# Second-projection products moved to the spare columns of the attention-product banks, with the tensor, scalar and vector queues reordered around them

A Trainium2 kernel in raw Bass, reviewed for correctness before it was run.

## The reference

~~~python
import numpy as np
import jax
import jax.numpy as jnp
def _softmax(x, axis=-1):
    return jax.nn.softmax(x, axis=axis)
def _gelu(x):
    return jax.nn.gelu(x, approximate=True)
def _silu(x):
    return jax.nn.silu(x)
def _sigmoid(x):
    return jax.nn.sigmoid(x)
def _layernorm(x, axis=-1, eps=1e-05):
    m = jnp.mean(x, axis=axis, keepdims=True)
    v = jnp.var(x, axis=axis, keepdims=True)
    return (x - m) / jnp.sqrt(v + eps)
def _scatter_add(tgt, idx, src, axis=0):
    return tgt.at[idx].add(src)
def _segment_sum(src, seg, n):
    return jax.ops.segment_sum(src, seg, n)
kernel_name = 'mk_conv_preact_d2_conv_nchw256_r4_9e6244'
def setup_inputs(seed: int=0):
    np.random.seed(seed)
    _w = jnp.asarray
    def _rec_inputs():
        import jax
        import jax.numpy as jnp
        _gk = jax.random.key(seed)
        x = -0.000125 + 0.9999 * jax.random.normal(jax.random.fold_in(_gk, 1), (2, 64, 64, 64), jnp.float32)
        return x
    x = _rec_inputs()
    def _L0_conv_setup():
        import jax, jax.numpy as jnp
        import numpy as np
        B, N, D = (2, 64, 64)
        key = jax.random.key(seed)
        ks = jax.random.split(key, 9)
        s = 1.0 / np.sqrt(D)
        return {'pair_repr': jax.random.normal(ks[0], (B, N, N, D), dtype=jnp.float32), 'Wa': jax.random.uniform(ks[1], (D, D), jnp.float32, -s, s), 'ba': jax.random.uniform(ks[2], (D,), jnp.float32, -s, s), 'Wb': jax.random.uniform(ks[3], (D, D), jnp.float32, -s, s), 'bb': jax.random.uniform(ks[4], (D,), jnp.float32, -s, s), 'Wg': jax.random.uniform(ks[5], (D, D), jnp.float32, -s, s), 'bg': jax.random.uniform(ks[6], (D,), jnp.float32, -s, s), 'Wo': jax.random.uniform(ks[7], (D, D), jnp.float32, -s, s), 'bo': jax.random.uniform(ks[8], (D,), jnp.float32, -s, s)}
    _L0_conv_all = _L0_conv_setup()
    _L0_conv_in = {k: v for k, v in _L0_conv_all.items() if k in ('Wa', 'ba', 'Wb', 'bb', 'Wg', 'bg', 'Wo', 'bo')}
    del _L0_conv_all
    def _L1_conv_setup():
        import jax, jax.numpy as jnp
        import numpy as np
        from jax import lax
        B, C, H, W = (8, 64, 32, 32)
        KS = 4
        key = jax.random.key(seed)
        x = jax.random.normal(key, (B, C, H, W), dtype=jnp.float32)
        k1 = jnp.array([1.0, 3.0, 3.0, 1.0], dtype=jnp.float32)
        k2 = jnp.outer(k1, k1)
        k2 = k2 / k2.sum() * 4.0
        filt = jnp.broadcast_to(k2[None, None, :, :], (C, 1, KS, KS)).astype(jnp.float32)
        return {'x': x, 'filt': filt}
    _L1_conv_all = _L1_conv_setup()
    _L1_conv_in = {k: v for k, v in _L1_conv_all.items() if k in ('filt',)}
    del _L1_conv_all
    return {'x': x, 'L0_conv_Wa': _L0_conv_in['Wa'], 'L0_conv_ba': _L0_conv_in['ba'], 'L0_conv_Wb': _L0_conv_in['Wb'], 'L0_conv_bb': _L0_conv_in['bb'], 'L0_conv_Wg': _L0_conv_in['Wg'], 'L0_conv_bg': _L0_conv_in['bg'], 'L0_conv_Wo': _L0_conv_in['Wo'], 'L0_conv_bo': _L0_conv_in['bo'], 'L1_conv_filt': _L1_conv_in['filt']}
def reference(x, L0_conv_Wa, L0_conv_ba, L0_conv_Wb, L0_conv_bb, L0_conv_Wg, L0_conv_bg, L0_conv_Wo, L0_conv_bo, L1_conv_filt):
    import jax
    import jax.numpy as jnp
    def _L0_conv_ref(pair_repr, Wa, ba, Wb, bb, Wg, bg, Wo, bo):
        import jax, jax.numpy as jnp
        import numpy as np
        B, N, D = (2, 64, 64)
        a = pair_repr @ Wa + ba
        b = pair_repr @ Wb + bb
        g = jax.nn.sigmoid(pair_repr @ Wg + bg)
        ab = jnp.einsum('bijk,bikl->bijl', a, b)
        return g * ab @ Wo + bo
    def _L1_conv_ref(x, filt):
        import jax, jax.numpy as jnp
        import numpy as np
        from jax import lax
        B, C, H, W = (8, 64, 32, 32)
        KS = 4
        k = filt.shape[-1]
        c = x.shape[1]
        pad = k - 2
        p0 = (pad + 1) // 2
        p1 = pad // 2
        return lax.conv_general_dilated(x, filt, window_strides=(2, 2), padding=((p0, p1 + 1), (p0, p1 + 1)), lhs_dilation=(2, 2), dimension_numbers=('NCHW', 'OIHW', 'NCHW'), feature_group_count=c)
    def _gn(v, G=32, eps=1e-05):
        B_, C_, H_, W_ = v.shape
        g = v.reshape(B_, G, C_ // G, H_, W_)
        m = jnp.mean(g, axis=(2, 3, 4), keepdims=True)
        s = jnp.var(g, axis=(2, 3, 4), keepdims=True)
        return ((g - m) / jnp.sqrt(s + eps)).reshape(v.shape)
    def _ln_c(v, eps=1e-06):
        m = jnp.mean(v, axis=1, keepdims=True)
        s = jnp.var(v, axis=1, keepdims=True)
        return (v - m) / jnp.sqrt(s + eps)
    def _ln_t(v, eps=1e-05):
        m = jnp.mean(v, axis=-1, keepdims=True)
        s = jnp.var(v, axis=-1, keepdims=True)
        return (v - m) / jnp.sqrt(s + eps)
    def _to_tokens(v):
        B_, C_, H_, W_ = v.shape
        return v.reshape(B_, C_, H_ * W_).transpose(0, 2, 1)
    def _from_tokens(t, like):
        B_, C_, H_, W_ = like.shape
        return t.transpose(0, 2, 1).reshape(B_, C_, H_, W_)
    x = x + _L0_conv_ref(_gn(x), L0_conv_Wa, L0_conv_ba, L0_conv_Wb, L0_conv_bb, L0_conv_Wg, L0_conv_bg, L0_conv_Wo, L0_conv_bo)
    x = x + _L1_conv_ref(_gn(x), L1_conv_filt)
    return x
_drawn_inputs = setup_inputs
def setup_inputs(seed=0):
    import zlib
    import numpy as np
    out = dict(_drawn_inputs(seed))
    spreads = {}
    factors = {}
    for name, (base, spread) in spreads.items():
        noise = np.random.default_rng([zlib.crc32(name.encode()), seed]).standard_normal(out[name].shape)
        drawn = base * np.exp(spread * noise) if base else spread * noise
        out[name] = jnp.asarray(drawn.astype(out[name].dtype))
    for name, factor in factors.items():
        out[name] = (out[name] * factor).astype(out[name].dtype)
    return out
~~~

## The kernel before

This version failed with a data race:

~~~text
PsumBankConflict: PSUM bank conflict (core 0): PE WRITE(ps_ot) and the earlier DVE READ(ps_ot) both use PSUM bank 5, partitions 0-31, and nothing orders them: the earlier instruction is DVE instruction #17 and engine PE is only synchronized with DVE instructions through #16. Two engines may not access one 2048-byte PSUM bank within the same 32-partition quadrant at the same time, reads included and whether or not their bytes overlap (here partitions 0-127 on DVE and 0-63 on PE): the bank is one single-ported RAM per partition and the hardware does not arbitrate. On trn2 the NEFF runs to completion and NRT reports TRAINIUM_NC_ERROR_TYPE_PSUM_COLLISION (NRT_EXEC_COMPLETED_WITH_ERR, code 1004), a colliding read can return corrupted data and a colliding Activation or DVE write is mostly dropped; measured for every pairing of a PE write, an Activation read or write and a DVE read or write in one block, clean across quadrants and across banks. Order the two with a semaphore wait, or put them on different banks. (neuron-cc's scheduler fences such pairs, in a pass concourse does not run; Tile serializes the accesses to each PSUM bank.)
Prior Instruction I-351 : DVE TensorCopy out=[dt.float32@rt_set+544:[[4096, 128], [64, 8], [1, 32]]] in=[dt.float32@ps_ot_set+576:[[1024, 128], [8, 8], [128, 4], [1, 8]]]  update:S[rt0_dve]++1
[cut]
~~~

~~~python
import numpy as np
import concourse.bass as bass
from concourse import mybir
from contextlib import ExitStack
WAVES = 4
ROWS = 8
CH = 4
TAPS = 16
def place():
    p = np.arange(128)
    return p // 8, p % 8
def mask_columns():
    p = np.arange(128)
    c, q = place()
    average = (c[:, None] // 2 == c[None, :] // 2) / 16.0
    above = (p[:, None] == p[None, :] + 1) & (q[None, :] != 7)
    bottom = average * (q == 7)[None, :]
    return [m.astype(np.float32) for m in (average, np.eye(128), above, bottom)]
def parameter_columns(Wa, ba, Wb, bb, Wg, bg, Wo, bo, filt):
    order = (8 * np.arange(8)[None, :] + np.arange(8)[:, None]).reshape(64)
    wa = np.concatenate([Wa[:, order]] * 2, axis=0)
    wg, wb, wo = (np.concatenate([m] * 2, axis=0) for m in (Wg, Wb, Wo))
    cols = np.tile(np.stack([ba[order], bg], axis=1), (2, 1))
    rows = np.tile(np.concatenate([bb, bo])[None, :], (128, 1))
    channel = 16 * np.arange(WAVES)[None, :] + place()[0][:, None]
    taps = filt.reshape(64, TAPS)[channel].reshape(128, WAVES * TAPS)
    return [wa, wg, wb, wo, cols, rows, taps]
def preact_pair_mix_blur(nc, x, params, out):
    fp32 = mybir.dt.float32
    ALU = mybir.AluOpType
    ACT = mybir.ActivationFunctionType
    B, C, H, D = x.shape
    UNITS = 2 * WAVES
    LAST = WAVES - 1
    EPS = 1e-5
    def slab_view(image, w, b):
        return image[b, 16 * w:16 * w + 16, :, :].rearrange("c (q r) d -> (c q) (r d)", r=ROWS)
    ctx = ExitStack()
    with ctx:
        def sb(name, shape):
            return ctx.enter_context(nc.sbuf_tensor(name, shape, fp32))
        def pb(name, shape):
            return ctx.enter_context(nc.psum_tensor(name, shape, fp32))
        def sem(name):
            return ctx.enter_context(nc.semaphore(name))
        par = sb("par", [128, params.shape[1]])
        ends = np.cumsum([0, 128, 128, 128, 128, 64, 64, 64, 64, 2, 2 * D, WAVES * TAPS]).tolist()
        average, ident, above, bottom, W_A, W_G, W_B, W_O, bcol, brow, ftap = (
            par[:, a:b] for a, b in zip(ends, ends[1:]))
        MASKS = ends[2]
        bb = brow[:, 0:D].rearrange("p (b n d) -> p b n d", b=1, n=1)
        bo = brow[:, D:2 * D].rearrange("p (n d) -> p n d", n=1)
        ftap = ftap.rearrange("p (w a b) -> p w a b", w=WAVES, a=4)
        xs = sb("xs", [128, WAVES, 2, ROWS, D])
        gn = sb("gn", [128, WAVES, ROWS, 2, D])
        xb = sb("xb", [128, WAVES, 2, ROWS, D])
        rt = sb("rt", [128, WAVES, ROWS * 128])
        at = sb("at", [128, 2, 2, CH, D])
        bsb = sb("bsb", [128, 2, 2, CH, D])
        gate = sb("gate", [128, 2, 2, 256])
        zt = sb("zt", [128, WAVES, ROWS * 128])
        x1 = sb("x1", [128, WAVES, 2, ROWS + 1, D + 1])
        x1b = sb("x1b", [128, ROWS, D])
        y = sb("y", [128, WAVES, 2, ROWS, D])
        prod = sb("prod", [128, 2, 2, ROWS, D])
        part = sb("part", [128, 2, WAVES, 2, 6])
        mv = sb("mv", [128, 2, WAVES, 2, 2])
        minus = sb("minus", [128, 2, 2, WAVES, 2])
        nmu = minus[:, :, 0, :, :]
        dev = sb("dev", [128, 2, WAVES, 2])
        square = sb("square", [128, 2, WAVES, 2])
        veps = sb("veps", [128, 2, WAVES, 2])
        rstd = sb("rstd", [128, 2, WAVES, 2])
        coef = sb("coef", [128, WAVES, 2, 5])
        terms = sb("terms", [128, WAVES, 2, 5])
        beta = coef[:, :, :, 4]
        taps = terms[:, :, 0, 0:4]
        tsum = sb("tsum", [128, WAVES])
        diag = sb("diag", [128, 4, 128])
        half = sb("half", [128, 4])
        warm = sb("warm", [128, 1])
        zeros = sb("zeros", [128, 128])
        ps_ag = pb("ps_ag", [128, 2, 512])
        ps_ab = pb("ps_ab", [128, 2, 512])
        ps_ot = pb("ps_ot", [128, 2, 512])
        ps_f = pb("ps_f", [128, 512])
        ps_s = pb("ps_s", [128, 512])
        last_acc = ps_ab[:, 1, :].rearrange("p (r d) -> p r d", d=D)
        MEANS, SQUARES, COPY = 0, 16, 24
        def below(w):
            return (ps_ot[:, 0, 0:2 * D] if w == LAST else ps_f[:, 0:2 * D]).rearrange("p (b d) -> p b d", b=2)
        masks_in, params_in = sem("masks_in"), sem("params_in")
        xs_in = [[sem(f"xs_in{w}_{b}") for b in range(2)] for w in range(WAVES)]
        stored = sem("stored")
        half_set, zeros_set = sem("half_set"), sem("zeros_set")
        dve_step, pool_step = sem("dve_step"), sem("pool_step")
        to_stat, stat_done, veps_ready = sem("to_stat"), sem("stat_done"), sem("veps_ready")
        minus_ready = sem("minus_ready")
        rstd_done, gn0_ready, gn_ready, xb_ready = sem("rstd_done"), sem("gn0_ready"), sem("gn_ready"), sem("xb_ready")
        t_done, rt_ready, rt0_dve = sem("t_done"), sem("rt_ready"), sem("rt0_dve")
        a_done, at_ready = sem("a_done"), sem("at_ready")
        b_done, bsb_ready = sem("b_done"), sem("bsb_ready")
        g_done, gate_ready = sem("g_done"), sem("gate_ready")
        ab_done, zt_ready = sem("ab_done"), sem("zt_ready")
        o_done, x1_ready = sem("o_done"), sem("x1_ready")
        taps_ready, diag_ready, nt_ready = sem("taps_ready"), sem("diag_ready"), sem("nt_ready")
        pad_ready, halo_done, halo_ready = sem("pad_ready"), sem("halo_done"), sem("halo_ready")
        coef_ready, prod_ready = sem("coef_ready"), sem("prod_ready")
        base0_ready, base1_ready = sem("base0_ready"), sem("base1_ready")
        right_ready = sem("right_ready")
        add_done, y_dve = sem("add_done"), sem("y_dve")
        last_base, last_sum, last_shift = sem("last_base"), sem("last_sum"), sem("last_shift")
        block = ctx.enter_context(nc.Block())
        XJOBS = [range(0, 1), range(1, 2), range(2, 4)]
        X1JOB = len(XJOBS)
        def nth(job, step):
            return 2 * job + step + 1
        def job_of(tile, job):
            k, ws = (0, XJOBS[job]) if job < X1JOB else (1, range(job - X1JOB, job - X1JOB + 1))
            cols = tile[:, k, ws.start:ws.stop]
            return cols.rearrange("p w b -> p (w b)") if len(cols.shape) == 3 else cols.rearrange("p w b s -> p (w b) s")
        def both_of(job):
            k, ws = (0, XJOBS[job]) if job < X1JOB else (1, range(job - X1JOB, job - X1JOB + 1))
            return minus[:, k, :, ws.start:ws.stop, :].rearrange("p s w b -> p s (w b)")
        def columns(job):
            return 2 * len(XJOBS[job]) if job < X1JOB else 2
        def unit_of(wave, n):
            return wave.rearrange("p (r t n x) -> p n t r x", r=ROWS, t=2, n=2)[:, n]
        def by_row(half):
            return half.rearrange("p t (r x) -> p t r x", r=ROWS)
        def rows_of(wave, n):
            return wave.rearrange("p (i r q) -> p i r q", r=ROWS, q=8)[:, :, 4 * n:4 * n + 4, :]
        def by_image(bank):
            return bank.rearrange("p (r i q) -> p i r q", r=4, q=8)
        @block.sync
        def _(sp):
            def load(w, b):
                sp.dma_start(xs[:, w, b, :, :].rearrange("p r d -> p (r d)"),
                             slab_view(x, w, b)).then_inc(xs_in[w][b], 16)
            load(0, 0)
            load(0, 1)
            sp.dma_start(par[:, 0:MASKS], params[:, 0:MASKS]).then_inc(masks_in, 16)
            sp.dma_start(par[:, MASKS:], params[:, MASKS:]).then_inc(params_in, 16)
            for w in range(1, WAVES):
                for b in range(2):
                    load(w, b)
            def store(w, b):
                sp.dma_start(slab_view(out, w, b),
                             y[:, w, b, :, :].rearrange("p r d -> p (r d)")).then_inc(stored, 16)
            for w in range(LAST):
                for b in range(2):
                    sp.wait_ge(add_done, 2 * w + b + 1)
                    store(w, b)
            for b in range(2):
                sp.wait_ge(y_dve, b + 1)
                store(LAST, b)
            sp.wait_ge(stored, 16 * 2 * WAVES)
        @block.gpsimd
        def _(pool):
            own_steps = [0]
            def link(ins):
                own_steps[0] += 1
                ins.then_inc(pool_step, 1)
                pool.wait_ge(pool_step, own_steps[0])
            def inverse_root(job):
                pool.wait_ge(veps_ready, job + 1)
                nc.gpsimd.tensor_tensor(job_of(rstd, job), job_of(veps, job), half[:, 0:columns(job)],
                                        ALU.pow).then_inc(rstd_done, 1)
            def filter_coefs(w):
                inverse_root(X1JOB + w)
                pool.wait_ge(rstd_done, X1JOB + w + 1)
                pool.wait_ge(nt_ready, w + 1)
                last = nc.gpsimd.tensor_tensor(
                    coef[:, w, :, :], terms[:, w, :, :],
                    rstd[:, 1, w, :].rearrange("p (b o) -> p b o", o=1).broadcast_to([128, 2, 5]), ALU.mult)
                if w < LAST:
                    link(last)
                    last = nc.gpsimd.tensor_scalar(coef[:, w, :, 0], coef[:, w, :, 0], 1.0, 1.0, ALU.add, ALU.mult)
                last.then_inc(coef_ready, 1)
            def filter_base(w):
                pool.wait_ge(coef_ready, w + 1)
                nc.gpsimd.tensor_scalar(y[:, w, 0, :, :], x1[:, w, 0, 0:ROWS, 0:D], coef[:, w, 0, 0:1], beta[:, w, 0:1],
                                        ALU.mult, ALU.add).then_inc(base0_ready, 1)
            def normalise(w):
                for b in range(2):
                    last = nc.gpsimd.tensor_scalar(gn[:, w, :, b, :], xs[:, w, b, :, :], nmu[:, 0, w, b:b + 1],
                                                   rstd[:, 0, w, b:b + 1], ALU.add, ALU.mult)
                last.then_inc(gn_ready, 1)
            def add_bo(w):
                for b in range(2):
                    pool.wait_ge(xs_in[w][b], 16)
                    nc.gpsimd.tensor_tensor(xb[:, w, b, :, :], xs[:, w, b, :, :],
                                            bo.broadcast_to([128, ROWS, D]), ALU.add).then_inc(xb_ready, 1)
            def add_product(w, b, k):
                n = 2 * w + b
                pool.wait_ge(prod_ready, 2 * n + k + 1)
                return nc.gpsimd.tensor_tensor(y[:, w, b, :, :], y[:, w, b, :, :], prod[:, n % 2, k, :, :], ALU.add)
            def add_products(w, b):
                pool.wait_ge(right_ready, 2 * w + b + 1)
                link(add_product(w, b, 0))
                add_product(w, b, 1).then_inc(add_done, 1)
            nc.gpsimd.memset(half[:], -0.5).then_inc(half_set, 1)
            pool.wait_ge(half_set, 1)
            inverse_root(0)
            pool.wait_ge(params_in, 16)
            pool.wait_ge(gn0_ready, 2)
            add_bo(0)
            inverse_root(1)
            pool.wait_ge(rstd_done, 2)
            normalise(1)
            add_bo(1)
            pool.wait_ge(taps_ready, 1)
            for k in range(4):
                last = nc.gpsimd.tensor_scalar(diag[:, k, :], ident, taps[:, LAST, k:k + 1], 0.0, ALU.mult, ALU.add)
            last.then_inc(diag_ready, 1)
            add_bo(2)
            inverse_root(2)
            pool.wait_ge(rstd_done, 3)
            normalise(2)
            normalise(3)
            add_bo(3)
            filter_coefs(0)
            filter_base(0)
            add_products(0, 0)
            add_products(0, 1)
            filter_coefs(1)
            filter_base(1)
            add_products(1, 0)
            add_products(1, 1)
            filter_coefs(2)
            filter_base(2)
            filter_coefs(LAST)
            add_products(2, 0)
            pool.wait_ge(right_ready, 6)
            add_product(2, 1, 0).then_inc(add_done, 1)
        @block.scalar
        def _(act):
            act.wait_ge(half_set, 1)
            nc.scalar.activation(warm[:], half[:, 0:1], ACT.Sigmoid)
            def transposed_out(w, n):
                act.wait_ge(t_done, 2 * w + n + 1)
                nc.scalar.activation(rows_of(rt[:, w, :], n), by_image(ps_ot[:, n, :]), ACT.Copy).then_inc(rt_ready, 1)
            def a_out(g):
                act.wait_ge(a_done, g + 1)
                if g >= 2:
                    act.wait_ge(ab_done, g - 1)
                nc.scalar.activation(at[:, g % 2, :, :, :].rearrange("p b c j -> p b (c j)"), ps_ag[:, :, 0:256],
                                     ACT.Identity, bias=bcol[:, 0:1]).then_inc(at_ready, 1)
            def gate_out(g):
                act.wait_ge(g_done, g + 1)
                if g >= 2:
                    act.wait_ge(zt_ready, g - 1)
                nc.scalar.activation(gate[:, g % 2, :, :], ps_ag[:, :, 256:512], ACT.Sigmoid, bias=bcol[:, 1:2]).then_inc(gate_ready, 1)
            def halo_out(w):
                act.wait_ge(halo_done, w + 1)
                nc.scalar.activation(x1[:, w, :, ROWS, 0:D], below(w), ACT.Copy).then_inc(halo_ready, 1)
                act.wait_ge(minus_ready, X1JOB + w + 1)
                nc.scalar.activation(x1[:, w, :, :, D],
                                     nmu[:, 1, w, :].rearrange("p (b r) -> p b r", r=1).broadcast_to([128, 2, ROWS + 1]),
                                     ACT.Copy, scale=-1.0).then_inc(pad_ready, 1)
                nc.scalar.activation(terms[:, w, :, 4], nmu[:, 1, w, :], ACT.Copy,
                                     scale=tsum[:, w:w + 1]).then_inc(nt_ready, 1)
            def filter_base1(w):
                act.wait_ge(coef_ready, w + 1)
                if w >= 1:
                    act.wait_ge(right_ready, 2 * w)
                nc.scalar.activation(ps_f[:].rearrange("p (r d) -> p r d", d=D), x1[:, w, 1, 0:ROWS, 0:D], ACT.Identity,
                                     bias=beta[:, w, 1:2], scale=coef[:, w, 1, 0:1]).then_inc(base1_ready, 1)
            def filter_product(w, b, k):
                n = 2 * w + b
                act.wait_ge(coef_ready, w + 1)
                act.wait_ge(halo_ready, w + 1)
                if n >= 2:
                    act.wait_ge(add_done, n - 1)
                nc.scalar.activation(prod[:, n % 2, k, :, :], x1[:, w, b, 1:ROWS + 1, k:D + k], ACT.Copy,
                                     scale=coef[:, w, b, k + 2:k + 3]).then_inc(prod_ready, 1)
            transposed_out(0, 0)
            act.wait_ge(params_in, 16)
            for g in range(UNITS):
                w, n = divmod(g, 2)
                a_out(g)
                if n == 0:
                    if w >= 2:
                        halo_out(w - 2)
                    gate_out(g)
                    if w >= 2:
                        filter_product(w - 2, 0, 0)
                else:
                    if w >= 2:
                        filter_product(w - 2, 0, 1)
                    if w + 1 < WAVES:
                        transposed_out(w + 1, 0)
                        transposed_out(w + 1, 1)
                    gate_out(g)
                    if w >= 2:
                        filter_base1(w - 2)
                        filter_product(w - 2, 1, 0)
                        filter_product(w - 2, 1, 1)
            halo_out(LAST - 1)
            act.wait_ge(x1_ready, 2 * LAST + 1)
            nc.scalar.activation(last_acc, x1[:, LAST, 0, 0:ROWS, 0:D], ACT.Copy,
                                 scale=taps[:, LAST, 0:1]).then_inc(last_base, 1)
            filter_product(LAST - 1, 0, 0)
            filter_product(LAST - 1, 0, 1)
            halo_out(LAST)
            filter_base1(LAST - 1)
            act.wait_ge(nt_ready, WAVES)
            act.wait_ge(add_done, 2 * LAST - 2)
            nc.scalar.activation(prod[:, 1, 1, :, :], x1[:, LAST, 0, 1:ROWS + 1, 0:D], ACT.Identity,
                                 bias=terms[:, LAST, 0, 4:5], scale=taps[:, LAST, 2:3]).then_inc(last_shift, 1)
            filter_product(LAST - 1, 1, 0)
            act.wait_ge(coef_ready, WAVES)
            nc.scalar.activation(x1b[:], x1[:, LAST, 1, 0:ROWS, 0:D], ACT.Identity,
                                 bias=beta[:, LAST, 1:2]).then_inc(last_base, 1)
        @block.vector
        def _(dve):
            steps = [0]
            def link(ins):
                steps[0] += 1
                ins.then_inc(dve_step, 1)
                dve.wait_ge(dve_step, steps[0])
            def x_part(w, b):
                dve.wait_ge(xs_in[w][b], 16)
                return nc.vector.bn_stats(part[:, 0, w, b, :], xs[:, w, b, :, :].rearrange("p r d -> p (r d)"))
            def x1_part(w, b):
                dve.wait_ge(x1_ready, 2 * w + b + 1)
                ins = nc.vector.bn_stats(part[:, 1, w, b, :], x1[:, w, b, 0:ROWS, 0:D])
                if b == 1:
                    link(ins)
            def aggregate(job):
                for n in range(columns(job)):
                    last = nc.vector.bn_aggr(job_of(mv, job)[:, n, :], job_of(part, job)[:, n, :])
                last.then_inc(to_stat, 1)
            def deviation(job):
                n = columns(job)
                mean = ps_s[:, MEANS:MEANS + n]
                dve.wait_ge(stat_done, nth(job, 0))
                nc.vector.tensor_scalar(both_of(job), ps_s[:, MEANS:MEANS + 16].rearrange("p (s n) -> p s n", s=2)[:, :, 0:n],
                                        -1.0, None, ALU.mult).then_inc(minus_ready, 1)
                nc.vector.tensor_tensor(job_of(dev, job), job_of(mv, job)[:, :, 0], mean, ALU.subtract)
                link(nc.vector.tensor_tensor(ps_s[:, COPY:COPY + n], job_of(mv, job)[:, :, 0], mean, ALU.subtract))
                nc.vector.tensor_tensor(job_of(square, job), job_of(dev, job), ps_s[:, COPY:COPY + n],
                                        ALU.mult).then_inc(to_stat, 1)
            def variance(job):
                n = columns(job)
                dve.wait_ge(stat_done, nth(job, 1))
                nc.vector.scalar_tensor_tensor(job_of(veps, job), ps_s[:, SQUARES:SQUARES + n], EPS, both_of(job)[:, 1, :],
                                               ALU.add, ALU.subtract).then_inc(veps_ready, 1)
            def b_out(g):
                dve.wait_ge(b_done, g + 1)
                if g >= 2:
                    dve.wait_ge(ab_done, g - 1)
                nc.vector.tensor_tensor(
                    bsb[:, g % 2, :, :, :],
                    ps_ot[:, :, 0:256].rearrange("p b (c l) -> p b c l", l=D),
                    bb.broadcast_to([128, 2, CH, D]), ALU.add).then_inc(bsb_ready, 1)
            def z_out(g):
                w, n = divmod(g, 2)
                dve.wait_ge(gate_ready, g + 1)
                dve.wait_ge(ab_done, g + 1)
                nc.vector.tensor_tensor(unit_of(zt[:, w, :], n), by_row(ps_ab[:, :, 0:256]), by_row(gate[:, g % 2, :, :]),
                                        ALU.mult).then_inc(zt_ready, 1)
            def x1_out(w, b):
                if b == 0:
                    dve.wait_ge(o_done, w + 1)
                dve.wait_ge(xb_ready, 2 * w + b + 1)
                nc.vector.tensor_tensor(x1[:, w, b, 0:ROWS, 0:D], ps_ot[:, b, :].rearrange("p (r d) -> p r d", d=D),
                                        xb[:, w, b, :, :], ALU.add).then_inc(x1_ready, 1)
            def filter_right(w, b):
                dve.wait_ge((base0_ready, base1_ready)[b], w + 1)
                dve.wait_ge(pad_ready, w + 1)
                base = (y[:, w, 0, :, :], ps_f[:].rearrange("p (r d) -> p r d", d=D))[b]
                nc.vector.scalar_tensor_tensor(y[:, w, b, :, :], x1[:, w, b, 0:ROWS, 1:D + 1], coef[:, w, b, 1:2], base,
                                               ALU.mult, ALU.add).then_inc(right_ready, 1)
            def filter_right_both(w):
                dve.wait_ge(base1_ready, w + 1)
                dve.wait_ge(halo_ready, w + 1)
                acc = ps_f[:].rearrange("p (r d) -> p r d", d=D)
                link(nc.vector.scalar_tensor_tensor(acc, x1[:, w, 1, 0:ROWS, 1:D + 1], coef[:, w, 1, 1:2], acc,
                                                    ALU.mult, ALU.add))
                nc.vector.scalar_tensor_tensor(y[:, w, 1, :, :], x1[:, w, 1, 1:ROWS + 1, 1:D + 1], coef[:, w, 1, 3:4], acc,
                                               ALU.mult, ALU.add).then_inc(right_ready, 1)
            def last_tap(k):
                row, col = k // 2, k % 2
                link(nc.vector.scalar_tensor_tensor(last_acc, x1[:, LAST, 0, row:ROWS + row, col:D + col],
                                                    taps[:, LAST, k:k + 1], last_acc, ALU.mult, ALU.add))
            nc.vector.memset(zeros[:], 0.0).then_inc(zeros_set, 1)
            for b in range(2):
                last = x_part(0, b)
            link(last)
            aggregate(0)
            deviation(0)
            variance(0)
            dve.wait_ge(rstd_done, 1)
            dve.wait_ge(minus_ready, 1)
            for n in range(2):
                for b in range(2):
                    last = nc.vector.tensor_scalar(gn[:, 0, 4 * n:4 * n + 4, b, :], xs[:, 0, b, 4 * n:4 * n + 4, :],
                                                   nmu[:, 0, 0, b:b + 1], rstd[:, 0, 0, b:b + 1], ALU.add, ALU.mult)
                last.then_inc(gn0_ready, 1)
            x_part(1, 0)
            dve.wait_ge(t_done, 2)
            for n in range(2):
                nc.vector.tensor_copy(rows_of(rt[:, 0, :], 1)[:, 8 * n:8 * n + 8],
                                      by_image(ps_ot[:, 1, :])[:, 8 * n:8 * n + 8]).then_inc(rt0_dve, 1)
            link(x_part(1, 1))
            aggregate(1)
            for g in range(UNITS):
                w, n = divmod(g, 2)
                if g == 0:
                    b_out(0)
                    deviation(1)
                    variance(1)
                    x_part(2, 0)
                    z_out(0)
                    x_part(2, 1)
                elif g == 1:
                    b_out(1)
                    x_part(3, 0)
                    link(x_part(3, 1))
                    aggregate(2)
                    dve.wait_ge(params_in, 16)
                    for b in range(2):
                        nc.vector.tensor_copy(terms[:, :, b, 0:4].rearrange("p w (a b) -> p w a b", b=2),
                                              ftap[:, :, 1:4:2, 1:4:2])
                    nc.vector.tensor_reduce(tsum[:], ftap[:, :, 1:4:2, 1:4:2], mybir.AxisListType.XY,
                                            ALU.add).then_inc(taps_ready, 1)
                    z_out(1)
                elif n == 0:
                    job = 2 if g == 2 else X1JOB + w - 2
                    deviation(job)
                    variance(job)
                    b_out(g)
                    x1_out(w - 1, 0)
                    x1_out(w - 1, 1)
                    z_out(g)
                    if w >= 2:
                        filter_right(w - 2, 0)
                else:
                    b_out(g)
                    x1_part(w - 1, 0)
                    if w == LAST:
                        z_out(g)
                    x1_part(w - 1, 1)
                    aggregate(X1JOB + w - 1)
                    if w < LAST:
                        z_out(g)
                    if w >= 2:
                        filter_right(w - 2, 1)
            job = X1JOB + LAST
            x1_out(LAST, 0)
            deviation(job - 1)
            x1_out(LAST, 1)
            variance(job - 1)
            x1_part(LAST, 0)
            x1_part(LAST, 1)
            aggregate(job)
            deviation(job)
            filter_right(LAST - 1, 0)
            variance(job)
            dve.wait_ge(last_base, 1)
            dve.wait_ge(pad_ready, WAVES)
            last_tap(1)
            dve.wait_ge(halo_ready, WAVES)
            last_tap(3)
            filter_right_both(LAST - 1)
            dve.wait_ge(last_shift, 1)
            link(nc.vector.tensor_tensor(last_acc, last_acc, prod[:, 1, 1, :, :], ALU.add))
            dve.wait_ge(rstd_done, job + 1)
            nc.vector.scalar_tensor_tensor(y[:, LAST, 0, :, :], last_acc, rstd[:, 1, LAST, 0:1], x1[:, LAST, 0, 0:ROWS, 0:D],
                                           ALU.mult, ALU.add).then_inc(y_dve, 1)
            dve.wait_ge(last_base, 2)
            dve.wait_ge(last_sum, 1)
            nc.vector.scalar_tensor_tensor(y[:, LAST, 1, :, :], ps_ag[:, 0, :].rearrange("p (r d) -> p r d", d=D),
                                           rstd[:, 1, LAST, 1:2], x1b[:], ALU.mult, ALU.add).then_inc(y_dve, 1)
        @block.tensor
        def _(pe):
            def idle_products(n, bank=ps_ab[:, 0, :]):
                for _ in range(n):
                    nc.tensor.matmul(bank[:, 0:128], zeros[:], zeros[:], start=True, stop=True)
            def stat_product(job, step):
                n = columns(job)
                pe.wait_ge(to_stat, nth(job, step))
                if step == 0:
                    if job >= 1:
                        pe.wait_ge(veps_ready, job)
                    nc.tensor.matmul(ps_s[:, MEANS:MEANS + 16].rearrange("p (s n) -> p s n", s=2)[:, :, 0:n], average,
                                     job_of(mv, job).rearrange("p n s -> p s n"), start=True,
                                     stop=True).then_inc(stat_done, 1)
                else:
                    pe.wait_ge(minus_ready, job + 1)
                    nc.tensor.matmul(ps_s[:, SQUARES:SQUARES + n], average, job_of(square, job), start=True,
                                     stop=True).then_inc(stat_done, 1)
            def transposes(w, n):
                if w == 0:
                    pe.wait_ge(gn0_ready, n + 1)
                else:
                    pe.wait_ge(gn_ready, w)
                    pe.wait_ge(bsb_ready, 2 * w)
                for r in range(4):
                    last = nc.tensor.matmul(
                        ps_ot[:, n, 128 * r:128 * r + 128].rearrange("p (x t q) -> p t x q", t=2, q=8),
                        gn[:, w, 4 * n + r, :, :].rearrange("p b d -> p (b d)"),
                        ident.rearrange("p (t x q) -> p t x q", t=2, q=8), start=True, stop=True, is_transpose=True)
                last.then_inc(t_done, 1)
            def unit_images(g, b, t):
                w, n = divmod(g, 2)
                return rt[64 * b:64 * b + 64, w, 512 * n:512 * n + 512].rearrange(
                    "p (c t r q) -> p t c r q", c=CH, t=2, q=8)[:, t]
            def product_a(g):
                if g >= 1:
                    pe.wait_ge(gate_ready, g)
                for b in range(2):
                    for t in range(2):
                        last = nc.tensor.matmul(
                            ps_ag[64 * t:64 * t + 64, b, 0:256].rearrange("p (c j) -> p c j", c=CH),
                            W_A[64 * b:64 * b + 64, :],
                            unit_images(g, b, t).rearrange("p c r q -> p c (r q)"), start=True, stop=True)
                last.then_inc(a_done, 1)
            def product_b(g):
                w, n = divmod(g, 2)
                if g == 0:
                    pe.wait_ge(rt0_dve, 1)
                elif g == 1:
                    pe.wait_ge(rt0_dve, 2)
                    pe.wait_ge(bsb_ready, 1)
                elif n == 1:
                    pe.wait_ge(x1_ready, 2 * w)
                pe.wait_ge(rt_ready, 2 * w + 1)
                for c in range(CH):
                    for b in range(2):
                        for t in range(2):
                            last = nc.tensor.matmul(
                                ps_ot[64 * t:64 * t + 64, b, 64 * c:64 * c + 64],
                                unit_images(g, b, t)[:, c].rearrange("p r q -> p (r q)"), W_B[64 * b:64 * b + 64, :],
                                start=True, stop=True)
                last.then_inc(b_done, 1)
            def product_g(g):
                pe.wait_ge(at_ready, g + 1)
                for b in range(2):
                    for t in range(2):
                        m = 64 * (b ^ t)
                        last = nc.tensor.matmul(
                            ps_ag[m:m + 64, t, 256:512].rearrange("p (r c q) -> p c r q", r=ROWS, q=8),
                            W_G[64 * b:64 * b + 64, :], unit_images(g, b, t), start=True, stop=True)
                last.then_inc(g_done, 1)
            def product_ab(g):
                pe.wait_ge(at_ready, g + 1)
                pe.wait_ge(bsb_ready, g + 1)
                if g >= 1:
                    pe.wait_ge(zt_ready, g)
                for c in range(CH):
                    for b in range(2):
                        for t in range(2):
                            m, k = 64 * (b ^ t), slice(64 * t, 64 * t + 64)
                            last = nc.tensor.matmul(
                                ps_ab[m:m + 64, t, 0:256].rearrange("p (r c q) -> p c r q", r=ROWS, q=8)[:, c],
                                bsb[k, g % 2, b, c, :],
                                at[k, g % 2, b, c, :].rearrange("p (r q) -> p r q", q=8), start=True, stop=True)
                last.then_inc(ab_done, 1)
            def product_o(w):
                pe.wait_ge(zt_ready, 2 * w + 2)
                pe.wait_ge(bsb_ready, UNITS if w == LAST else 2 * w + 3)
                for r in range(ROWS):
                    for h in range(2):
                        for t in range(2):
                            last = nc.tensor.matmul(
                                ps_ot[64 * t:64 * t + 64, h ^ t, 64 * r:64 * r + 64],
                                zt[64 * h:64 * h + 64, w, 128 * r + 64 * t:128 * r + 64 * t + 64],
                                W_O[64 * h:64 * h + 64, :], start=True, stop=True)
                last.then_inc(o_done, 1)
            def halo(w):
                pe.wait_ge(x1_ready, 2 * w + 2)
                pe.wait_ge(to_stat, nth(X1JOB + w, 0))
                if 1 <= w < LAST:
                    pe.wait_ge(right_ready, 2 * w)
                mean = mv[:, 1, w, :, 0].rearrange("p (b d) -> p b d", d=1).broadcast_to([128, 2, D])
                nc.tensor.matmul(below(w), above, x1[:, w, :, 0, 0:D], start=True, stop=False)
                nc.tensor.matmul(below(w), bottom, mean, start=False, stop=True).then_inc(halo_done, 1)
            def last_product(k):
                row, col = k // 2, k % 2
                return nc.tensor.matmul(ps_ag[:, 0, :].rearrange("p (r d) -> p r d", d=D), diag[:, k, :],
                                        x1[:, LAST, 1, row:ROWS + row, col:D + col], start=(k == 0), stop=(k == 3))
            pe.wait_ge(zeros_set, 1)
            idle_products(10)
            pe.wait_ge(masks_in, 16)
            stat_product(0, 0)
            idle_products(2)
            stat_product(0, 1)
            idle_products(7)
            transposes(0, 0)
            transposes(0, 1)
            idle_products(4)
            pe.wait_ge(params_in, 16)
            for g in range(UNITS):
                w, n = divmod(g, 2)
                product_b(g)
                product_a(g)
                if g == 0:
                    stat_product(1, 0)
                    stat_product(1, 1)
                elif n == 0:
                    job = 2 if g == 2 else X1JOB + w - 2
                    stat_product(job, 0)
                    if w >= 2:
                        halo(w - 2)
                    stat_product(job, 1)
                    product_o(w - 1)
                elif w + 1 < WAVES:
                    transposes(w + 1, 0)
                    transposes(w + 1, 1)
                product_g(g)
                product_ab(g)
            idle_products(2, ps_ot[:, 0, :])
            product_o(LAST)
            stat_product(X1JOB + LAST - 1, 0)
            halo(LAST - 1)
            stat_product(X1JOB + LAST - 1, 1)
            idle_products(4)
            pe.wait_ge(diag_ready, 1)
            pe.wait_ge(gate_ready, UNITS)
            pe.wait_ge(x1_ready, 2 * WAVES)
            last_product(0)
            stat_product(X1JOB + LAST, 0)
            halo(LAST)
            stat_product(X1JOB + LAST, 1)
            pe.wait_ge(pad_ready, WAVES)
            last_product(1)
            pe.wait_ge(halo_ready, WAVES)
            last_product(2)
            last_product(3).then_inc(last_sum, 1)
def kernel(x, L0_conv_Wa, L0_conv_ba, L0_conv_Wb, L0_conv_bb, L0_conv_Wg, L0_conv_bg, L0_conv_Wo, L0_conv_bo,
           L1_conv_filt):
    import concourse.bacc as _bacc
    from concourse.bass_utils import run_bass_kernel_spmd as _run
    given = [np.asarray(a) for a in (L0_conv_Wa, L0_conv_ba, L0_conv_Wb, L0_conv_bb, L0_conv_Wg, L0_conv_bg,
                                     L0_conv_Wo, L0_conv_bo, L1_conv_filt)]
    arrays = {
        "x": np.ascontiguousarray(x),
        "params": np.ascontiguousarray(np.concatenate(mask_columns() + parameter_columns(*given), axis=1)),
    }
    nc = _bacc.Bacc("TRN2", target_bir_lowering=False, num_devices=1)
    args = [nc.dram_tensor(n, a.shape, mybir.dt.from_np(a.dtype), kind="ExternalInput").ap()
            for n, a in arrays.items()]
    out = nc.dram_tensor("out", arrays["x"].shape, mybir.dt.float32, kind="ExternalOutput").ap()
    preact_pair_mix_blur(nc, *args, out)
    return _run(nc, [arrays], core_ids=[0]).results[0]["out"]
~~~

## The change

The `b` projection leaves `ps_ot` and goes to columns 256:512 of `ps_ab`, which were idle during the unit loop. `ps_ot` then carries only transposes, the output product, the last halo and two idle products, so a wave's transposes no longer share banks with projection results. Waits move with the data: `product_b` waits on `zt_ready`, the transposes wait on individual `x1_ready` counts, and `product_o` waits on `rt_ready`. Transposes, statistics products and evacuations are reordered so each queue meets its inputs earlier.

~~~diff
--- before.py
+++ after.py
@@ -277,20 +277,24 @@
             transposed_out(0, 0)
             act.wait_ge(params_in, 16)
             for g in range(UNITS):
                 w, n = divmod(g, 2)
-                a_out(g)
                 if n == 0:
+                    a_out(g)
                     if w >= 2:
                         halo_out(w - 2)
                     gate_out(g)
                     if w >= 2:
                         filter_product(w - 2, 0, 0)
                 else:
+                    if 1 <= w < LAST:
+                        transposed_out(w + 1, 0)
+                    a_out(g)
                     if w >= 2:
                         filter_product(w - 2, 0, 1)
-                    if w + 1 < WAVES:
+                    if w == 0:
                         transposed_out(w + 1, 0)
+                    if w < LAST:
                         transposed_out(w + 1, 1)
                     gate_out(g)
                     if w >= 2:
                         filter_base1(w - 2)
@@ -351,9 +355,9 @@
                 if g >= 2:
                     dve.wait_ge(ab_done, g - 1)
                 nc.vector.tensor_tensor(
                     bsb[:, g % 2, :, :, :],
-                    ps_ot[:, :, 0:256].rearrange("p b (c l) -> p b c l", l=D),
+                    ps_ab[:, :, 256:512].rearrange("p b (c l) -> p b c l", l=D),
                     bb.broadcast_to([128, 2, CH, D]), ALU.add).then_inc(bsb_ready, 1)
             def z_out(g):
                 w, n = divmod(g, 2)
                 dve.wait_ge(gate_ready, g + 1)
@@ -390,32 +394,32 @@
             link(last)
             aggregate(0)
             deviation(0)
             variance(0)
+            x_part(1, 0)
             dve.wait_ge(rstd_done, 1)
             dve.wait_ge(minus_ready, 1)
             for n in range(2):
                 for b in range(2):
                     last = nc.vector.tensor_scalar(gn[:, 0, 4 * n:4 * n + 4, b, :], xs[:, 0, b, 4 * n:4 * n + 4, :],
                                                    nmu[:, 0, 0, b:b + 1], rstd[:, 0, 0, b:b + 1], ALU.add, ALU.mult)
                 last.then_inc(gn0_ready, 1)
-            x_part(1, 0)
+            link(x_part(1, 1))
             dve.wait_ge(t_done, 2)
             for n in range(2):
                 nc.vector.tensor_copy(rows_of(rt[:, 0, :], 1)[:, 8 * n:8 * n + 8],
                                       by_image(ps_ot[:, 1, :])[:, 8 * n:8 * n + 8]).then_inc(rt0_dve, 1)
-            link(x_part(1, 1))
             aggregate(1)
+            x_part(2, 0)
             for g in range(UNITS):
                 w, n = divmod(g, 2)
                 if g == 0:
+                    deviation(1)
                     b_out(0)
-                    deviation(1)
                     variance(1)
-                    x_part(2, 0)
                     z_out(0)
+                elif g == 1:
                     x_part(2, 1)
-                elif g == 1:
                     b_out(1)
                     x_part(3, 0)
                     link(x_part(3, 1))
                     aggregate(2)
@@ -495,9 +499,10 @@
                 if w == 0:
                     pe.wait_ge(gn0_ready, n + 1)
                 else:
                     pe.wait_ge(gn_ready, w)
-                    pe.wait_ge(bsb_ready, 2 * w)
+                    if w >= 2:
+                        pe.wait_ge(x1_ready, 2 * w - 3 + n)
                 for r in range(4):
                     last = nc.tensor.matmul(
                         ps_ot[:, n, 128 * r:128 * r + 128].rearrange("p (x t q) -> p t x q", t=2, q=8),
                         gn[:, w, 4 * n + r, :, :].rearrange("p b d -> p (b d)"),
@@ -507,8 +512,12 @@
                 w, n = divmod(g, 2)
                 return rt[64 * b:64 * b + 64, w, 512 * n:512 * n + 512].rearrange(
                     "p (c t r q) -> p t c r q", c=CH, t=2, q=8)[:, t]
             def product_a(g):
+                w = g // 2
+                if g < 2:
+                    pe.wait_ge(rt0_dve, g + 1)
+                pe.wait_ge(rt_ready, 2 * w + 1)
                 if g >= 1:
                     pe.wait_ge(gate_ready, g)
                 for b in range(2):
                     for t in range(2):
@@ -517,22 +526,15 @@
                             W_A[64 * b:64 * b + 64, :],
                             unit_images(g, b, t).rearrange("p c r q -> p c (r q)"), start=True, stop=True)
                 last.then_inc(a_done, 1)
             def product_b(g):
-                w, n = divmod(g, 2)
-                if g == 0:
-                    pe.wait_ge(rt0_dve, 1)
-                elif g == 1:
-                    pe.wait_ge(rt0_dve, 2)
-                    pe.wait_ge(bsb_ready, 1)
-                elif n == 1:
-                    pe.wait_ge(x1_ready, 2 * w)
-                pe.wait_ge(rt_ready, 2 * w + 1)
+                if g >= 1:
+                    pe.wait_ge(zt_ready, g)
                 for c in range(CH):
                     for b in range(2):
                         for t in range(2):
                             last = nc.tensor.matmul(
-                                ps_ot[64 * t:64 * t + 64, b, 64 * c:64 * c + 64],
+                                ps_ab[64 * t:64 * t + 64, b, 256 + 64 * c:320 + 64 * c],
                                 unit_images(g, b, t)[:, c].rearrange("p r q -> p (r q)"), W_B[64 * b:64 * b + 64, :],
                                 start=True, stop=True)
                 last.then_inc(b_done, 1)
             def product_g(g):
@@ -546,10 +548,8 @@
                 last.then_inc(g_done, 1)
             def product_ab(g):
                 pe.wait_ge(at_ready, g + 1)
                 pe.wait_ge(bsb_ready, g + 1)
-                if g >= 1:
-                    pe.wait_ge(zt_ready, g)
                 for c in range(CH):
                     for b in range(2):
                         for t in range(2):
                             m, k = 64 * (b ^ t), slice(64 * t, 64 * t + 64)
@@ -559,9 +559,12 @@
                                 at[k, g % 2, b, c, :].rearrange("p (r q) -> p r q", q=8), start=True, stop=True)
                 last.then_inc(ab_done, 1)
             def product_o(w):
                 pe.wait_ge(zt_ready, 2 * w + 2)
-                pe.wait_ge(bsb_ready, UNITS if w == LAST else 2 * w + 3)
+                if w == LAST:
+                    pe.wait_ge(x1_ready, 2 * LAST)
+                else:
+                    pe.wait_ge(rt_ready, 2 * w + 3)
                 for r in range(ROWS):
                     for h in range(2):
                         for t in range(2):
                             last = nc.tensor.matmul(
@@ -593,22 +596,32 @@
             idle_products(4)
             pe.wait_ge(params_in, 16)
             for g in range(UNITS):
                 w, n = divmod(g, 2)
-                product_b(g)
-                product_a(g)
                 if g == 0:
+                    product_a(g)
                     stat_product(1, 0)
+                    product_b(g)
                     stat_product(1, 1)
                 elif n == 0:
                     job = 2 if g == 2 else X1JOB + w - 2
                     stat_product(job, 0)
+                    product_a(g)
                     if w >= 2:
                         halo(w - 2)
+                    product_b(g)
                     stat_product(job, 1)
                     product_o(w - 1)
-                elif w + 1 < WAVES:
+                elif g == 1 or w == LAST:
+                    product_a(g)
+                    product_b(g)
+                    if g == 1:
+                        transposes(w + 1, 0)
+                        transposes(w + 1, 1)
+                else:
                     transposes(w + 1, 0)
+                    product_a(g)
+                    product_b(g)
                     transposes(w + 1, 1)
                 product_g(g)
                 product_ab(g)
             idle_products(2, ps_ot[:, 0, :])
~~~

## The check

The check is the build for the chip, then a run in the instruction-level simulator with its race detector on. The run must end, and the outputs must be finite and agree with the reference within bounds. The ways it can end:

A. it passes
B. a data race: two accesses to the same memory (SBUF, PSUM or DRAM) that nothing orders, a PSUM bank conflict among them
C. a semaphore race: a wait that different increments can meet, or an increment or clear that is not ordered with a wait and can change what the wait sees
D. deadlock or hang: instructions wait on each other for ever, whether the build finds the cycle, the simulator stops, or the run times out
E. NaN or inf turns up in an output or on the way
F. wrong values: finite, but they differ from the reference by more than the check allows
G. a read of memory that was never written or still holds another tile's data, or an access out of bounds
H. the build refuses the kernel: no space, an operand or instruction that the hardware rules do not allow, or a check of the builder such as low-precision accumulation
I. the chip stops the program with an error

## The review, before the run

**The reported conflict.** PE wrote `ps_ot` in `product_b(0)` while DVE's second `rt` copy still read bank 1 of it. `product_b` now writes `ps_ab`. The next PE write to that bank is `transposes(1,1)`, which follows `product_a(1)` and its `pe.wait_ge(rt0_dve, g + 1)` with value 2. Closed.

**`ps_ab`, both banks, is now shared by two products. This deserves the least trust.**
- `product_b(g)` waits `zt_ready >= g`. That covers `z_out(g-1)` and, by DVE order, `b_out(g-1)`.
- `product_ab(g)` drops its own `zt_ready` wait, but it always follows `product_b(g)` on PE. Its `bsb_ready >= g + 1` covers `b_out(g)`.
- `z_out(g)` waits `ab_done >= g + 1`. PE's next write to these banks is `product_b(g+1)`.
- Every product here is a single start/stop matmul, so cleared written-bits lose nothing. Columns 0:256 and 256:512 are fully written before being read.
- Row tile b goes to bank b in `product_b` and row tile t to bank t in `product_ab`, so two row tiles never meet in one bank.
- The final `idle_products(4)` touches bank 0 after `zt_ready >= 8`. ACT's `last_acc` is in bank 1 and waits `x1_ready >= 7`, which follows `z_out(7)`.

**`ps_ot`.**
- `transposes(1,0)` follows `rt_ready >= 1`.
- `transposes(2,n)` waits `x1_ready >= 1 + n`, and `transposes(3,n)` waits `3 + n`. `x1_out(w-2, n)` reads exactly bank n, so each count frees exactly that bank.
- `product_o(0)`, `(1)`, `(2)` wait `rt_ready >= 3, 5, 7`, which is the second evacuation of waves 1, 2, 3.
- The two idle products on bank 0 after unit 7 have no wait of their own. PE has already seen `zt_ready >= 7` from `z_out(6)`, and DVE issues that after `x1_out(2,0)` and `x1_out(2,1)`.
- `product_o(LAST)` waits `x1_ready >= 6`. `halo(LAST)` waits 8.

**`rt` and `ps_ag`.** `rt_ready` rises once for wave 0 and twice for each later wave, so `2 * w + 1` is right and ends at 7. Unit 0 reads columns 0:512 while DVE's second copy writes only columns from 544 on. `product_b` inherits these waits because it always follows `product_a`. `product_a` waits `gate_ready >= g` and `product_g` waits `at_ready >= g + 1`, so ACT reads and PE writes alternate.

**Double buffers.** `at` and `bsb` are reused after `ab_done >= g - 1`, and `gate` after `zt_ready >= g - 1`. None of these changed.

**Deadlock.**
- Unit 0: PE runs a, stat(1,0), b, stat(1,1). DVE runs `deviation(1)`, `b_out(0)`, `variance(1)`. The orders agree.
- Unit 1: PE runs a, b, both transposes, then g. ACT runs `a_out`, both evacuations, then the gate. `gn_ready >= 1` needs only `variance(1)`, already past on DVE.
- Units 3 and 5: PE runs the first transpose, a, b, the second transpose, g. ACT runs the first evacuation, `a_out`, the second evacuation, the gate. The needed `x1_ready` and `gn_ready` come from earlier DVE units and from Pool.
- Unit 6: `halo(1)` needs `right_ready >= 2`, from the end of DVE unit 5. That needs `base1_ready`, issued after `gate_out(5)`, and PE has already fed it.

**Counts.** `to_stat` still rises aggregate(j), deviation(j) for jobs 0 to 6, so `nth` holds. The moved `x_part` calls still precede a `link` on the last part before each aggregate. Loads do not wait on compute, so the earlier wait for wave 1 is only a delay.

**`ps_s`, `ps_f` and the tail.** `stat_product(job,0)` waits `veps_ready >= job`. Halos 1 and 2 wait `right_ready >= 2 * w`. The last-wave taps wait on `pad_ready`, `halo_ready` and `last_shift`. Pool's 11 `prod_ready` and six `add_done` counts match.

**Layouts and numerics.** `256 + 64 * c:320 + 64 * c` matches the `(c l)` view in `b_out`. Each DVE instruction has at most one PSUM input. The arithmetic is unchanged. The remaining doubt is unchanged late code that the earlier run may not have exercised.

Chances: A 86, B 6, C 1, D 3, E 0.5, F 2, G 0.5, H 0.5, I 0.5.

Forecast: A

## The result

The version passed the check.

## Why

The report on the earlier version fixes the starting point. The second `rt` copy on DVE, which reads `ps_ot` from offset 576, collided in PSUM bank 5 with a PE write to `ps_ot`. PE was ordered only with the first copy. In the old code `product_b(0)` waited `rt0_dve` 1 and wrote both banks of `ps_ot`.

**The reported place.** `product_b` now writes `ps_ab[64 * t:64 * t + 64, b, 256 + 64 * c:320 + 64 * c]`. The next PE write to bank 1 of `ps_ot` is `transposes(1,1)`. It follows `product_a(1)`, which waits `rt0_dve` 2.

A second order exists too. `stat_product(1,0)` waits `to_stat` 3, which is `aggregate(1)`, and DVE issues that after both copies. PE now runs it before `product_b(0)`. By the code, that order alone would have closed the old conflict. Moving only one of the two was not run.

**`ps_ab`, now with two products per bank.** Four steps take turns in each unit:
- From unit 1 on, `product_b(g)` writes after `pe.wait_ge(zt_ready, g)`, so `z_out(g-1)` has finished reading.
- `b_out(g)` reads after `b_done` reaches g + 1.
- `product_ab(g)` writes after `pe.wait_ge(bsb_ready, g + 1)`. Before, the writes of `product_ab` needed that wait for their data alone; it now also keeps them off a bank DVE is reading.
- `z_out(g)` reads after `ab_done` reaches g + 1.

Disjoint columns would not be enough, because a conflict is counted by bank and quadrant. Had the `zt_ready` wait stayed in `product_ab`, `product_b(1)` could have written while `z_out(0)` read. The latest DVE step that PE's earlier waits cover is `b_out(0)`, which DVE issues before `z_out(0)`. That variant was not run. Each product is a single matmul with `start=True, stop=True`, so clearing written-bits over the bank loses no partial sum.

**`ps_ot`, transposes after the output product.** `pe.wait_ge(x1_ready, 2 * w - 3 + n)` gives 1 and 2 for wave 2, and 3 and 4 for wave 3. These are exactly the counts of `x1_out(w-2, n)`, the reader of bank n. One less would leave wave 2's first transpose without a guard. At that point PE has seen `b_out(2)`, which DVE issues before `x1_out(0,0)`. That slip was not run.

**`product_o`.** It waits `rt_ready` 3, 5 and 7 for the first three waves, the second evacuation each time. `product_a` of the same unit has already waited for the same number, so this wait is a spare.

**Idle products on `ps_ot` bank 0.** They carry no wait. `product_b(7)` has seen `zt_ready` 7, from `z_out(6)`, which DVE issues after both reads in `x1_out(2, ·)`.

**Progress.** From unit 1 on, `z_out(g-1)` precedes `b_out(g)` on DVE, so the new `product_b` wait always looks backward. In unit 0 PE runs a, stat step 0, b, stat step 1, while DVE runs `deviation(1)`, `b_out(0)`, `variance(1)`. Had stat step 1 come before `product_b(0)` while DVE kept `b_out(0)` before `deviation(1)`, PE would have waited for the deviation and DVE for the product. That was not run.

**Not settled.** The earlier output is cut after the first instruction of the pair, and it does not show whether other conflicts existed. No run isolates any one moved wait. Nothing shown measures speed.

## On a chip

The skill's PSUM page says the chip does not arbitrate a bank, that a run with a collision goes on to its end and returns status 1004, and that a read near the edge of the overlap can be wrong even without that error; by the code, every pair traced above is ordered by a semaphore. The page on ScalarE activation LUTs gives `Sigmoid` a 40-ulp generation budget, so the chip's gate values may differ slightly from the reference's. No chip run and no timing is shown.

## The review in hindsight

The forecast was right. The deciding step was the walk through `ps_ab`: it treated the two column halves as one shared resource, found `product_b` waiting for `z_out(g-1)`, and saw that `product_ab` could lose its own `zt_ready` wait because it always follows `product_b` on PE. It also derived the order for the idle products, which have no wait, from DVE program order rather than assuming it.

It credited the closing of the reported conflict to the move and to `rt0_dve` 2. That argument is complete. It did not mention that the new place of `stat_product(1, 0)` also orders PE behind both copies. The line "Pool's 11 `prod_ready`" is loose: ScalarE makes those 11 increments through `filter_product`, and Pool waits for them. The count itself is correct. Its closing doubt about late code was fair, since the earlier run had failed.

## What to carry to other kernels

When a product moves into spare columns of an occupied PSUM bank, list every reader and writer of the whole bank and check that they take turns, because the conflict is by bank and quadrant and not by column. Check that the release wait stands before the first writer of the new sequence; a later writer on the same engine inherits that order, but it still needs an order of its own behind any reader that comes between the two writers. When queues are reordered, check that each new wait points at something the other engine can finish without anything the waiting engine issues after that wait, and count the value for each trip, since an off-by-one may leave a bank unguarded.
